# A change to a kernel

A Trainium2 kernel in raw Bass. Each change is traced through the code before it is run; then its result is given, and at the end why.

## The inputs

From the reference program:

~~~python
kernel_name = 'mk_adaln_d1_jaxref_r2_1c199f'
~~~

The reference program's inputs, by name, type and shape:

~~~text
L0_attn_x: float32 [1, 8192, 512]
L0_attn_Wq: float32 [1024, 512]
L0_attn_Wk: float32 [1024, 512]
L0_attn_Wv: float32 [1024, 512]
L0_attn_Wo: float32 [512, 1024]
L0_attn_Wg: float32 [1024, 512]
L0_attn_Wog: float32 [1024, 512]
L0_attn_Wd: float32 [16, 512]
L0_attn_bd: float32 [16]
L0_attn_norm_w: float32 [1024]
L0_ffn_W_r: float32 [512, 512]
L0_ffn_W_k: float32 [512, 512]
L0_ffn_W_v: float32 [512, 512]
L0_ffn_mu_r: float32 [512]
L0_ffn_mu_k: float32 [512]
L0_c: float32 [1, 512]
L0_wmod: float32 [512, 3072]
~~~

## The kernel

This version passes the check below. Parts that the changes do not touch are left out, as marked.

~~~python
from contextlib import ExitStack
import concourse.bass as bass
from concourse import mybir
F32 = mybir.dt.float32
F32R = mybir.dt.float32r
ALU = mybir.AluOpType
ACT = mybir.ActivationFunctionType
P = 128
DM = 512
HID = 1024
H = 16
DH = HID // H
TOK = 8192
CH = 128
NC = 2
T = NC * CH
NT = TOK // T
KD = DM // P
NP = HID // P
# ... lines 20 to 22 left out
def hold(eng, sem, value):
    if isinstance(value, int) and value <= 0:
        return
    eng.wait_ge(sem, value)
def signals(nc, ctx, prefix, names):
    return {n: ctx.enter_context(nc.semaphore(f"{prefix}_{n}")) for n in names.split()}
def three_passes(nc, out, w_hi, w_lo, x_hi, x_lo, first, last):
    nc.tensor.matmul(out, w_hi, x_hi, start=first, stop=False)
    nc.tensor.matmul(out, w_hi, x_lo, start=False, stop=False)
    return nc.tensor.matmul(out, w_lo, x_hi, start=False, stop=last)
def norm_parts(nc, ctx, name, sets):
    n = {"s": signals(nc, ctx, name, "x stats mv var_eps rstd xn")}
    for part, shape in (("x", [P, NC, DM]), ("stats", [P, sets, NC, 6]), ("mv", [P, sets, NC, 2]),
                        ("var_eps", [P, sets, NC]), ("rstd", [P, sets, NC])):
        n[part] = ctx.enter_context(nc.sbuf_tensor(f"{name}_norm_{part}", shape, F32))
    return n
def prepare(nc, t, jobs, name, norm=None, x_first=None, first=None):
    NS, NB = 4, 4
    is_mod = [len(job) == 2 for job in jobs]
    before = lambda flags, n: sum(flags[:n])
    banks_before = lambda n: 4 * (n - before(is_mod, n))
    with ExitStack() as ctx:
        stage = [ctx.enter_context(nc.sbuf_tensor(f"{name}_stage{n}", [P, 4, 512], F32)) for n in range(NS)]
        sums = ctx.enter_context(nc.sbuf_tensor(f"{name}_sums", [P, 2, 512], F32))
        bank = [ctx.enter_context(nc.psum_tensor(f"{name}_ps{n}", [P, 512], F32)) for n in range(NB)]
# ... lines 48 to 50 left out
        loaded = [ctx.enter_context(nc.semaphore(f"{name}_loaded{n}")) for n in range(NS)]
# ... lines 52 to 58 left out
        block = ctx.enter_context(nc.Block())
# ... lines 60 to 143 left out
        def _(dve):
# ... lines 145 to 163 left out
            for n, job in enumerate(jobs):
# ... lines 165 to 182 left out
                if is_mod[n]:
                    m = before(is_mod, n)
                    dve.wait_ge(loaded[n % NS], 16 * (n // NS + 1))
                    for k in range(KD):
                        rows, weight = stage[n % NS][:, k, :], t["silu_c"][:, k:k + 1]
# ... lines 188 to 190 left out
                            nc.vector.tensor_scalar(sums[:, m % 2, :], rows, weight, None, ALU.mult).then_inc(s["sum"], 1)
# ... lines 192 to 202 left out
                for k, (hi, lo, col_scale) in enumerate(job[2]):
                    m = banks_before(n) + k
                    dve.wait_ge(s["hi"], m + 1)
                    if col_scale is None:
                        nc.vector.tensor_tensor(lo, bank[m % NB][:, :], hi.bitcast(F32),
                                                ALU.subtract).then_inc(s["lo"], 1)
                    else:
                        nc.vector.scalar_tensor_tensor(out=lo, in0=bank[m % NB][:, :], scalar=col_scale,
                                                       in1=hi.bitcast(F32), op0=ALU.mult,
                                                       op1=ALU.subtract).then_inc(s["lo"], 1)
                if n == 1 and first:
# ... lines 214 to 217 left out
                    nc.vector.tensor_tensor(t["wd_lo"][:, :, :], wd_t, t["wd_hi"][:, :, :].bitcast(F32), ALU.subtract)
                    vecs = wd_ps[:, KD * H:KD * H + NV]
                    nc.vector.tensor_copy(t["mu"][:, :, :],
                                          vecs[:, 0:2 * KD].rearrange("p (m k) -> p m k", m=2)).then_inc(s["mu"], 1)
# ... lines 222 to 279 stand in the diff
USES += [(kind, b) for b in range(5, NP) for kind in KINDS] + [("v", 4), ("v", 5)]
BY_ACT = [u for u in USES if u[0] != "k"]
NU, NA = len(USES), len(BY_ACT)
# ... lines 283 to 289 stand in the diff
        def ps(name, shape):
            return ctx.enter_context(nc.psum_tensor(name, shape, F32))
        x = norm["x"]
        hT, h_hi, h_lo = h_parts
# ... lines 294 to 316 left out
        m_rows = sb("m_rows", [P, KD, 512])
# ... lines 318 to 324 left out
        psO = [psP[:, :, e, :] for e in range(2)]
        psH = [psP[:, :, 2 + e, :] for e in range(2)]
        psM = psP[:, 1, 2, 0:KD]
        psJ = [ps(f"psJ{n}", [P, 512]) for n in range(2)]
        psT = ps("psT", [P, 2, T])
        psX = ps("psX", [P, 2, NC, P])
        psN = psT[0:2 * NC * H, 0, 0:CH]
        psC = psT[:, 1, NC * H:5 * NC * H]
# ... lines 333 to 346 stand in the diff
                i, u = i - 1, u + NU
                if isinstance(i, int) and i < 0:
                    return
            kind, b = USES[u]
            if kind == "k":
                hold(eng, s["k"], NP * i + b + 1)
# ... lines 353 to 366 left out
        def grow_rows(sp, i, p):
            hold(sp, s["qg"], NP * i + p - 1)
            sp.dma_start(grown[:, p % 2, :],
                         cum_b[i, 1, 2 * p:2 * p + 2, :].unsqueeze(1).to_broadcast([2, DH, T])
                         ).then_inc(grow[p % 2], 16)
        m_buffer = [m_rows, cum_rows[:, :, :, :].rearrange("p a b t -> p a (b t)")]
        m_loaded = [ctx.enter_context(nc.semaphore(f"m_loaded{n}")) for n in range(2)]
        def load_mod(sp, m):
            hold(sp, s["m_sum"], KD * (m - 1))
# ... lines 376 to 390 stand in the diff
                        sp.dma_start(h_v[i, :, part, :, :], h[:, :, :].bitcast(F32)).then_inc(s["h_kept"], 16)
                if not gla and d == 1:
                    for m in range(2, len(MODS)):
                        load_mod(sp, m)
                if prep > 1 and d == (1 if gla else 2):
                    sp.wait_ge(s["xT"], KD * (i + 2))
                    sp.dma_start(x[:, :, :], x_v[i + 2]).then_inc(s["x"], 16)
# ... lines 398 to 400 left out
                if gla and d < 2:
                    for p in (2 * d, 2 * d + 1):
                        spread_rows(sp, j, p + 4)
                if gla and d > 0:
                    store_o(sp, j, 2 * d - 2)
                    store_o(sp, j, 2 * d - 1)
# ... lines 407 to 417 stand in the diff
                sp.wait_ge(s["n_out"], i + 1)
                for b in range(2):
                    sp.dma_start(cum_v[i, :, b, :, :], cum_out[:, b * DH:(b + 1) * DH]).then_inc(s["n_rows"], 16)
# ... lines 421 to 426 left out
        @block.sync
        def _(sp):
            sp.wait_ge(s["xT"], KD)
            sp.dma_start(x[:, :, :], x_v[1]).then_inc(s["x"], 16)
            load_mod(sp, 0)
# ... lines 432 to 446 stand in the diff
            bank = psJ[u % 2]
            evacuated(pe, i, u - 2)
            for k in range(KD):
# ... lines 450 to 455 left out
                if kind == "v":
                    c, at, n = (b // 2, b % 2 * VZ, VZ) if b < 4 else (b - 4, 0, 512)
# ... lines 458 to 463 left out
                if k == 0 and turns_decay:
                    nc.tensor.transpose(psN, w_new[:, 0:2, :].rearrange("p a b -> p (a b)"),
                                        t["ident"][:, :]).then_inc(s["n_turned"], 1)
# ... lines 467 to 473 left out
                    last = nc.tensor.transpose(psX[:, e, c, :], kg[:, 2 * d + e, c * CH:(c + 1) * CH], t["ident"][:, :])
            last.then_inc(s["kT"], 1)
        def turn_x(pe, n, half):
# ... lines 477 to 482 left out
            for k in range(2):
                for c in range(NC):
                    at = (2 * half + k) * P
                    last = nc.tensor.transpose(psT[:, k, c * CH:(c + 1) * CH], x[:, c, at:at + P], t["ident"][:, :])
# ... lines 487 to 520 left out
        def add_kv(pe, d):
            for e in range(2):
                p = 2 * d + e
                for c in range(NC):
                    for b in range(2):
                        for h in range(2):
                            r, rows = slice(h * DH, (h + 1) * DH), slice(b * DH, (b + 1) * DH)
# ... lines 528 to 531 left out
        def scores(pe, d):
            for e in range(2):
                p = 2 * d + e
                for c in range(NC):
                    for b in range(2):
                        for h in range(2):
                            r, rows = slice(h * DH, (h + 1) * DH), slice(b * DH, (b + 1) * DH)
                            at = slice(c * CH + b * DH, c * CH + (b + 1) * DH)
                            last = nc.tensor.matmul(psS[e][rows, h, c * DH:(c + 1) * DH], kg[r, p, at], q[r, p, at],
                                                    start=True, stop=True, tile_position=(h * DH, b * DH))
            last.then_inc(s["score"], 1)
        def finish_mod(pe, m):
            pe.wait_ge(s["m_sum"], KD * (m + 1))
            hold(pe, s["m_out"], m)
            for b in range(KD):
# ... lines 547 to 553 stand in the diff
                behind = (j, d + 1) if gla and d + 1 < ND else (i, 0) if proj and d + 1 == ND else None
                follows = d > 0 or not opens
# ... lines 556 to 559 left out
                if gla and d == 0:
                    project(j, "v", 4, pe)
                    project(j, "v", 5, pe)
                if not gla and 2 * d in MOD_STEPS:
                    finish_mod(pe, MOD_STEPS.index(2 * d))
                if prep and (d == 0 if gla else d in (1, 2)):
                    turn_x(pe, i + 1, 0 if gla else d - 1)
# ... lines 567 to 572 stand in the diff
                    last = nc.tensor.matmul(psC[:, 2 * NC * H:4 * NC * H], t["ones"][:, :],
                                            g_half[:, :, :].rearrange("p b n -> p (b n)"), start=True, stop=True)
                    last.then_inc(s["cum"], 1)
                if proj and (d > 0 or not gla):
                    project(i, "g", 2 * d, pe, ready=ready if gla else None)
                elif gla:
# ... lines 579 to 584 stand in the diff
                        add_held(pe)
                    add_kv(pe, d)
                    scores(pe, d)
                if proj and gla and d == 0:
# ... lines 589 to 599 stand in the diff
                        pe.wait_ge(s["w_new"], i + 1)
# ... lines 601 to 604 left out
                    if not gla and 2 * d + 1 in MOD_STEPS:
# ... lines 606 to 608 left out
                    project(i, "k", 2 * d + 1, pe, turned=behind)
        @block.tensor
        def _(pe):
            turn_x(pe, 0, 0)
            turn_x(pe, 0, 1)
# ... lines 614 to 624 stand in the diff
        def affine_h(act, n, half):
# ... lines 626 to 628 left out
            for k in (2 * half, 2 * half + 1):
                nc.scalar.activation(hT[:, k, :], psT[:, k % 2, :], ACT.Identity, bias=t["mod"][:, SA, k:k + 1],
                                     scale=t["ca1"][:, k:k + 1]).then_inc(s["hT"], 1)
        def round_h(act, i):
            act.wait_ge(s["hT"], KD * (i + 1))
            hold(act, s["proj"], NU * i)
            hold(act, s["h_kept"], 32 * i)
            for k in range(KD):
                nc.scalar.copy(h_hi[:, k, :], hT[:, k, :]).then_inc(s["h_hi"], 1)
        def copy_v(act, i, b):
            bank = psJ[USES.index(("v", b)) % 2]
# ... lines 640 to 649 left out
        def copy_g(act, i, b):
            act.wait_ge(s["proj"], proj_done(i, ("g", b)))
            hold(act, s["k"], NP * i + b - 1)
            nc.scalar.activation(gate[:, b % 2, :], psJ[USES.index(("g", b)) % 2][:, 0:T], ACT.Tanh,
                                 scale=0.5).then_inc(s["by_act"], 1)
# ... lines 655 to 659 left out
        def copy_q(act, i, b):
# ... lines 661 to 663 left out
            nc.scalar.copy(q[:, b, :], psJ[USES.index(("q", b)) % 2][:, 0:T]).then_inc(s["by_act"], 1)
# ... lines 665 to 670 left out
        def keep_state(act, j, d):
            m = ND * j + d
            hold(act, s["gla"], m)
            for e in range(2):
                p = 2 * d + e
                hold(act, s["state"], NP * (j - 1) + p + 1)
                nc.scalar.copy(held[:, e, :], state[:, p, :]).then_inc(s["held"], 1)
        def copy_o(act, j, d):
# ... lines 679 to 686 stand in the diff
            hold(act, s["gla"], n // 2 if isinstance(n, int) else ND * j + p // 2)
            if p == 0:
                act.wait_ge(s["cur"], j + 1)
            for c in range(NC):
                for h in range(2):
# ... lines 692 to 706 stand in the diff
                    keep_state(act, j, d)
                    if d == 0:
                        copy_v(act, j, 5)
                    if d > 0 or not opens:
                        copy_o(act, j if d else j - 1, (d - 1) % ND)
                    if proj and d == 0:
                        copy_g(act, i, 0)
                    decays(act, j, 2 * d)
                if proj:
# ... lines 716 to 726 stand in the diff
                            copy_v(act, i, b)
                    copy_g(act, i, 2 * d + 1)
                    if d == 2:
                        softplus(act, i)
                    copy_q(act, i, 2 * d + 1)
                if prep and d in ((0, 1) if gla else (1, 2)):
                    affine_h(act, i + 1, d if gla else d - 1)
        @block.scalar
        def _(act):
            affine_h(act, 0, 0)
            affine_h(act, 0, 1)
# ... lines 738 to 749 stand in the diff
            for c in range(NC):
# ... lines 751 to 758 left out
            nc.vector.tensor_scalar(var_eps[:, :], mv[:, :, 1], LN_EPS, None, ALU.add).then_inc(s["var_eps"], 1)
        def norm_x(dve, n):
            dve.wait_ge(s["rstd"], n + 1)
            for c in range(NC):
                nc.vector.tensor_scalar(x[:, c, :], x[:, c, :], mv[:, c, 0:1], rstd[:, c:c + 1], ALU.subtract,
                                        ALU.mult).then_inc(s["xn"], 1)
        def rest_h(dve, i, k):
            dve.wait_ge(s["h_hi"], KD * i + k + 1)
            nc.vector.tensor_tensor(h_lo[:, k, :], hT[:, k, :], h_hi[:, k, :].bitcast(F32),
                                    ALU.subtract).then_inc(s["h_lo"], 1)
        def gate_k(dve, i, b):
            dve.wait_ge(s["by_act"], act_done(i, ("g", b)))
# ... lines 771 to 795 left out
        def weigh_mod(dve, m):
            dve.wait_ge(m_loaded[m % 2], 16 * (m // 2 + 1))
            hold(dve, s["m_read"], m)
            for k in range(KD):
                rows, weight = m_buffer[m % 2][:, k, :], t["silu_c"][:, k:k + 1]
                if k == 0:
                    nc.vector.tensor_scalar(m_sums[:, :], rows, weight, None, ALU.mult).then_inc(s["m_sum"], 1)
                else:
                    dve.wait_ge(s["m_sum"], KD * m + k)
                    nc.vector.scalar_tensor_tensor(out=m_sums[:, :], in0=rows, scalar=weight, in1=m_sums[:, :],
                                                   op0=ALU.mult, op1=ALU.add).then_inc(s["m_sum"], 1)
        def keep_mod(dve, m):
# ... lines 808 to 813 left out
            if v in (GA, GB):
# ... lines 815 to 819 left out
                nc.vector.tensor_scalar(sign[:, 3, :], sign[:, 0, :], -1.0, None, ALU.add).then_inc(s["gate"], 1)
                dve.wait_ge(s["gate"], 3 * m + 2)
                nc.vector.tensor_tensor(t["ga" if v == GA else "gb"][:, :], sign[:, 2, :], sign[:, 3, :],
                                        ALU.mult).then_inc(s["gate"], 1)
                dve.wait_ge(s["gate"], 3 * m + 3)
# ... lines 825 to 833 stand in the diff
                p = 2 * d + e
                n = NP * j + p
                dve.wait_ge(s["held"], n + 1)
                for m in range(4):
# ... lines 838 to 841 left out
                    nc.vector.scalar_tensor_tensor(out=into, in0=mid[:, e, m - 1, :] if m else state[:, p, :],
                                                   scalar=w_all[:, c, b, p:p + 1], in1=psK[e][:, b, c, :], op0=ALU.mult,
                                                   op1=ALU.add).then_inc(done, 1)
        def weigh_scores(dve, j, d):
            for e in range(2):
                dve.wait_ge(s["e"], NP * j + 2 * d + e + 1)
                pr = prob[:, e, :, :].rearrange("p (h c) t -> p h (c t)", h=2)
                nc.vector.tensor_tensor(pr, pr, psS[e], ALU.mult).then_inc(s["prob"], 1)
        def add_bias(dve, i):
            dve.wait_ge(s["by_act"], act_done(i, ("v", 3)))
            nc.vector.tensor_tensor(zt[:, 1, :, :], zt[:, 0, :, :],
                                    t["bd"][:, :].unsqueeze(1).to_broadcast([P, NC, H]),
                                    ALU.add).then_inc(s["zb"], 1)
            dve.wait_ge(s["zb"], i + 1)
            nc.vector.scalar_tensor_tensor(out=zt[:, 2, :, :], in0=zt[:, 1, :, :], scalar=-1.0,
                                           in1=zt[:, 1, :, :], op0=ALU.mult, op1=ALU.min).then_inc(s["softin"], 1)
        def log_decay(dve, i):
# ... lines 859 to 862 left out
            for b in range(2):
                rows = slice(b * DH, (b + 1) * DH)
# ... lines 865 to 881 left out
        def dve_first(dve, i):
# ... lines 883 to 886 left out
            for b in range(NP):
# ... lines 888 to 898 left out
                if b == 6:
# ... lines 900 to 906 stand in the diff
                    for k in range(KD):
                        rest_h(dve, i, k)
                if proj and d > 0:
# ... lines 910 to 915 stand in the diff
                    gate_k(dve, i, 2 * d)
                if proj and d == 3:
                    keep_rows(dve, i)
                if d > 0:
                    sum_o(dve, j, d - 1)
                weigh_scores(dve, j, d)
                if prep > 1 and d == 2:
                    norm_stats(dve, i + 2)
                if prep > 1 and d == 3:
                    norm_x(dve, i + 2)
                if proj and d == 2:
                    add_bias(dve, i)
# ... lines 928 to 936 stand in the diff
                gate_k(dve, i, NP - 1)
        @block.vector
        def _(dve):
# ... lines 940 to 942 left out
            for b in range(2):
                rows = slice(b * DH, (b + 1) * DH)
                nc.vector.tensor_scalar(later[rows, :], t["upto"][rows, rows], -1.0, -1.0e30, ALU.add, ALU.mult)
            nc.vector.memset(state[:, :, :], 0.0).then_inc(s["zero"], 1)
# ... lines 947 to 958 stand in the diff
            nc.gpsimd.tensor_tensor(rstd[:, :], var_eps[:, :], t["minus_half"][:, 0:NC], ALU.pow).then_inc(s["rstd"], 1)
        def mask_rows(pool, i, p):
            pool.wait_ge(spread[p % 4], 32 * (NP // 4 * i + p // 4 + 1))
            hold(pool, s["mask"], NP * i + p)
            nc.gpsimd.tensor_tensor(tick[:, 1:2], t["zeros"][:, :], t["zeros"][:, :], ALU.mult)
# ... lines 964 to 976 stand in the diff
                    rsqrt(pool, i + 2)
        @block.gpsimd
        def _(pool):
# ... lines 980 to 991 stand in the diff
        def ps(name, shape):
            return ctx.enter_context(nc.psum_tensor(name, shape, F32))
        h_hi, h_lo = h_next
        sb("o_filler", [P, 80])
        o = sb("o_cols", [P, NP, T])
        og = sb("og", [P, 2, 2, T])
# ... lines 998 to 1019 left out
        psT = ps("psT2", [P, KD, T])
# ... lines 1021 to 1032 left out
        block = ctx.enter_context(nc.Block())
# ... lines 1034 to 1041 left out
        def sp_tile(sp, i, att, ffn, prep):
            j = i - 1
            if att:
                hold(sp, s["keep"], i)
                sp.dma_start(x1[:, :, :], x_v[i]).then_inc(s["xb"], 16)
            if prep:
                sp.wait_ge(s["og"], 4 * (i + 1))
                load_h(sp, i + 1)
            if prep:
                sp.wait_ge(s["zl"], 4 * (i + 1))
                load_o(sp, i + 1)
            if ffn:
                for c in range(NC):
                    sp.wait_ge(s["fin"], NC * j + c + 1)
                    sp.dma_start(out_v[j, :, c, :], r[:, c, :]).then_inc(s["store"], 16)
# ... lines 1057 to 1066 left out
        def turn(pe, src, sem):
            for k in range(KD):
                for c in range(NC):
                    last = nc.tensor.transpose(psT[:, k, c * CH:(c + 1) * CH], src[:, c, k * P:(k + 1) * P],
                                               t["ident"][:, :])
                last.then_inc(sem, 1)
        def rows_product(bank, a_hi, a_lo, w, c, half, blocks, ready=()):
# ... lines 1074 to 1085 left out
        def pe_end(pe, j):
            pe.wait_ge(s["xr"], j + 1)
            pe.wait_ge(s["relu"], KD * j)
            for c in range(NC):
                rows_product(psW[c], *rows_end, W["r"], c, 0, KD).then_inc(s["rr"], 1)
# ... lines 1091 to 1099 left out
            for c in range(NC):
                ready = [(k, pe, s["ka"], KD * j + k + 1) for k in range(KD)]
                rows_product(psR[c], *acts_end, W["v2"], c, 0, KD, ready if c == 0 else ()).then_inc(s["kv"], 1)
        def pe_tile(pe, i, att, ffn, prep, behind=False):
# ... lines 1104 to 1109 stand in the diff
                    if n < 2:
                        hold(pe, s["relu"], KD * (i - 1))
                    else:
                        pe.wait_ge(s["sg"], 4 * i + n - 1)
                    for b in range(2 * n, 2 * n + 2):
                        for k in range(KD):
                            wh, wl = (a[:, k, b * P:(b + 1) * P] for a in W["og"])
                            last = three_passes(nc, psG[n % 2][:, b % 2 * T:(b % 2 + 1) * T], wh, wl, h_hi[:, k, :],
                                                h_lo[:, k, :], k == 0, k == KD - 1)
                    last.then_inc(s["og"], 1)
            if ffn and behind:
                turn_x2(pe, j)
            if att:
                pe.wait_ge(s["sum1"], i + 1)
                hold(pe, s["fin1"], NC * j)
                for c in range(NC):
                    last = nc.tensor.matmul(psR[0][:, c:c + 1], sq[:, 0, c * CH:(c + 1) * CH], t["ones"][:, 0:1],
# ... lines 1127 to 1136 stand in the diff
                hold(pe, s["fin1"], NC * j)
                for c in range(NC):
                    rows_product(psR[c], ra_hi, ra_lo, W["r"], c, 0, KD).then_inc(s["rr"], 1)
            if att and not prep:
                turn_x2(pe, i)
            if ffn:
                pe.wait_ge(s["xk"], j + 1)
                pe.wait_ge(s["x1"], NC * (i + 1) if att else NC * i)
# ... lines 1145 to 1152 left out
                for c in range(NC):
                    ready = [(k, pe, s["ka"], KD * j + k + 1) for k in range(KD)]
                    rows_product(psR[c], ra_hi, ra_lo, W["v2"], c, 0, KD, ready if c == 0 else ()).then_inc(s["kv"], 1)
        @block.tensor
        def _(pe):
# ... lines 1158 to 1163 left out
        def act_tile(act, i, att, ffn, prep):
# ... lines 1165 to 1317 left out
                nc.vector.tensor_copy(h2[:, :, 0:1], h2[:, :, T:T + 1]).then_inc(s["last"], 1)
# ... lines 1319 to 1357 left out
        def pool_tile(pool, i, att, ffn, prep):
            if att:
                pool.wait_ge(s["sq"], 2 * (i + 1))
                nc.gpsimd.tensor_tensor(sq[:, 0:4, :], sq[:, 0:4, :], sq[:, 4:8, :], ALU.add).then_inc(s["sum4"], 1)
                pool.wait_ge(s["sum4"], i + 1)
                nc.gpsimd.tensor_tensor(sq[:, 0:2, :], sq[:, 0:2, :], sq[:, 2:4, :], ALU.add).then_inc(s["sum2"], 1)
                pool.wait_ge(s["sum2"], i + 1)
                nc.gpsimd.tensor_tensor(sq[:, 0, :], sq[:, 0, :], sq[:, 1, :], ALU.add).then_inc(s["sum1"], 1)
                rsqrt(pool, 1, i, s["ve3"], s["rstd3"])
                rsqrt(pool, 0, i, s["ve2"], s["rstd2"])
# ... lines 1368 to 1374 left out
def adaln_gla_block(nc, x, wq, wk, wv, wo, wg, wog, wd, bd, norm_w, w_r, w_k, w_v, mu_r, mu_k, c, wmod, out):
    o_dram = nc.dram_tensor("o_dram", (NT, P, NP, T), F32).ap()
    x_v = x.rearrange("a (i c p) d -> (a i) p c d", c=NC, p=CH)
    out_v = out.rearrange("a (i c p) d -> (a i) p c d", c=NC, p=CH)
    cum_dram = nc.dram_tensor("cum_dram", (NT, 2 * H, T), F32).ap()
    cum_v = cum_dram.rearrange("i (a c) (b d t) -> i a b c d t", c=1, b=2, d=NC)
    cum_b = cum_dram.rearrange("i (a h) t -> i a h t", a=2)
    h_dram = nc.dram_tensor("h_dram", (NT, P, 2, KD * T), F32).ap()
    h_v = h_dram.rearrange("i p a (k t) -> i p a k t", k=KD)
    o_v = o_dram.rearrange("i p b (c t) -> i p b c t", c=NC)
    with ExitStack() as ctx:
        t = {}
        for name, shape, dt in (
            ("ones", [P, P], F32), ("ident", [P, P], F32), ("upto", [P, P], F32), ("after", [P, P], F32),
            ("zeros", [P, 1], F32), ("minus_half", [P, 4], F32), ("bd", [P, H], F32),
            ("mu", [P, 2, KD], F32), ("one_minus_mu", [P, 2, KD], F32), ("norm_w", [P, NP], F32),
            ("silu_c", [P, KD], F32), ("mod", [P, 6, KD], F32), ("ca1", [P, KD], F32), ("cb1", [P, KD], F32),
            ("ga", [P, KD], F32), ("gb", [P, KD], F32),
# ... lines 1393 to 1396 left out
        wmod_v = wmod.rearrange("(p t) (v n) -> v p t n", t=KD, v=6)
        def pair(ctx2, name, blocks, width):
            return [ctx2.enter_context(nc.sbuf_tensor(f"w_{name}_{part}", [P, blocks, width], F32R))
                    for part in ("hi", "lo")]
        def rows(w, n):
            return w.rearrange("(n r p) d -> n p r d", r=4, p=P)[n]
        with ExitStack() as first:
            W = {name: pair(first, name, KD, HID) for name in "qgk"}
            W["v0"] = pair(first, "v0", KD, 512 + H)
            norm = norm_parts(nc, first, "an", 1)
            first.enter_context(nc.sbuf_tensor("a_filler", [P, 8], F32))
            W["v1"] = pair(first, "v1", KD, 512)
            t["wd_hi"], t["wd_lo"] = (a[:, :, 512:512 + H] for a in W["v0"])
            h_parts = [first.enter_context(nc.sbuf_tensor(name, [P, KD, T], dt))
                       for name, dt in (("hT", F32), ("h_hi", F32R), ("h_lo", F32R))]
            jobs = []
            for name, w in (("q", wq), ("g", wg), ("k", wk), ("v", wv)):
                for n in range(2):
                    half = t["half"][:, 0:1] if name == "k" else None
                    into, at = (W[f"v{n}"], 0) if name == "v" else (W[name], n * 512)
                    cols = [(*(a[:, k, at:at + 512] for a in into), half) for k in range(KD)]
                    jobs.append((rows(w, n), None, cols))
                if name == "g":
                    jobs += [(wmod_v[v], v) for v in (SA, CA)]
            prepare(nc, t, jobs, "p", norm, x_v[0], small)
        with ExitStack() as second:
# ... lines 1423 to 1446 stand in the diff
def kernel(**inputs):
    import numpy as _np
# ... lines 1449 to 1453 left out
    for name in _INS:
        a = _np.ascontiguousarray(inputs[name])
        arrays[f"in_{name}_dram"] = a
        args.append(nc.dram_tensor(f"in_{name}_dram", a.shape, _mybir.dt.from_np(a.dtype), kind="ExternalInput").ap())
# ... lines 1458 to 1461 left out
~~~

## The check

Each version is built for the chip and then run in the instruction-level simulator with its race detector on. The run must end, and the outputs must be finite and agree with the reference within bounds. A version can fail by a data race, a semaphore race, a deadlock, NaN or inf, wrong values, a read of memory that it has not written, or a refusal by the build. The simulator fills memory that was never written with NaN and refuses most reads of bytes that still belong to an earlier tile. The race detector takes semaphore waits and drains, with what follows from them, as order. Queue order serves between TensorE's matmuls and transposes, except in the row-tile case below; on another engine it does not order a compute instruction's write after an earlier compute instruction's read, whatever the distance. It also counts as data races, when nothing orders them, two engines on one PSUM bank and 32-partition quadrant, reads included; two matmuls from different row tiles of one tiling mode into one bank and quadrant; and two Pool instructions in which different Q7 cores both read or both write the same 16 partitions, the cores being counted from each operand's start partition. A wait on an engine's compute instruction covers its earlier compute instructions. Most reads of SBUF or PSUM bytes last written under another tensor's name are refused, padding included.

## Change 1, to the kernel above

~~~diff
--- before.py
+++ after.py
@@ -222,58 +222,6 @@
                     nc.vector.tensor_copy(t["norm_w"][:, :], vecs[:, 2 * KD:])
                     dve.wait_ge(s["mu"], 1)
                     nc.vector.tensor_scalar(t["one_minus_mu"][:, :, :], t["mu"][:, :, :], -1.0, 1.0, ALU.mult, ALU.add)
-def weight_steps(nc, t, jobs, s, loaded, stage, scaled, bank):
-    NS, NB = len(stage), len(bank)
-    scales = [job[1] is not None for job in jobs]
-    scaled_before = lambda n: sum(scales[:n])
-    def load(eng, n):
-        if n >= NS and scales[n - NS]:
-            eng.wait_ge(s["scaled"], scaled_before(n - NS + 1))
-        elif n >= NS:
-            eng.wait_ge(s["read"], n - NS + 1)
-        eng.dma_start(stage[n % NS][:, :, :], jobs[n][0]).then_inc(loaded[n % NS], 16)
-    def scale(pool, n):
-        earlier = [m for m in range(n) if scales[m]]
-        pool.wait_ge(loaded[n % NS], 16 * (n // NS + 1))
-        if earlier:
-            pool.wait_ge(s["read"], earlier[-1] + 1)
-        for r in range(4):
-            last = nc.gpsimd.tensor_scalar(scaled[:, r, :], stage[n % NS][:, r, :], jobs[n][1][:, r:r + 1],
-                                           1.0, ALU.mult, ALU.mult)
-        last.then_inc(s["scaled"], 1)
-    def turn(pe, n):
-        if scales[n]:
-            pe.wait_ge(s["scaled"], scaled_before(n + 1))
-        else:
-            pe.wait_ge(loaded[n % NS], 16 * (n // NS + 1))
-        src = scaled if scales[n] else stage[n % NS]
-        for k in range(4):
-            hold(pe, s["lo"], 4 * n + k - NB + 1)
-            for r in range(4):
-                last = nc.tensor.transpose(bank[(4 * n + k) % NB][:, r * P:(r + 1) * P], src[:, r, k * P:(k + 1) * P],
-                                           t["ident"][:, :])
-            last.then_inc(s["turned" if k < 3 else "read"], 1)
-    def round_hi(act, n):
-        for k, (hi, _, col_scale) in enumerate(jobs[n][2]):
-            src = bank[(4 * n + k) % NB]
-            if k < 3:
-                act.wait_ge(s["turned"], 3 * n + k + 1)
-            else:
-                act.wait_ge(s["read"], n + 1)
-            if col_scale is None:
-                nc.scalar.copy(hi, src[:, :]).then_inc(s["hi"], 1)
-            else:
-                nc.scalar.activation(hi, src[:, :], ACT.Copy, scale=col_scale).then_inc(s["hi"], 1)
-    def rest_lo(dve, n):
-        for k, (hi, lo, col_scale) in enumerate(jobs[n][2]):
-            src = bank[(4 * n + k) % NB]
-            dve.wait_ge(s["hi"], 4 * n + k + 1)
-            if col_scale is None:
-                nc.vector.tensor_tensor(lo, src[:, :], hi.bitcast(F32), ALU.subtract).then_inc(s["lo"], 1)
-            else:
-                nc.vector.scalar_tensor_tensor(out=lo, in0=src[:, :], scalar=col_scale, in1=hi.bitcast(F32),
-                                               op0=ALU.mult, op1=ALU.subtract).then_inc(s["lo"], 1)
-    return load, scale, turn, round_hi, rest_lo
 KINDS = "gqk"
 VZ = (512 + H) // 2
 USES = [(kind, b) for b in range(5) for kind in KINDS] + [("v", b) for b in range(4)]
@@ -283,7 +231,7 @@
 ND = NP // 2
 MODS = (GA, GB, SB, CB)
 MOD_STEPS = (1, 2, 4, 6)
-def attention_pass(nc, t, W, norm, h_parts, next_jobs, stage, h_next, h_loaded, wmod_v, x_v, o_v, h_v, cum_v, cum_b):
+def attention_pass(nc, t, W, norm, h_parts, chunks, w_loads, h_next, h_loaded, wmod_v, x_v, o_v, h_v, cum_v, cum_b):
     with ExitStack() as ctx:
         def sb(name, shape, dt=F32):
             return ctx.enter_context(nc.sbuf_tensor(name, shape, dt))
@@ -333,14 +281,15 @@
         s = signals(nc, ctx, "a", "xT hT h_hi h_lo h_kept zb softin e1 l soft g_raw cum w_new n_turned n_out n_rows "
                  "m_sum m_read m_out gate cur proj by_act k e mask score prob kT kw inc mid state held qg gla o_part o zero")
         s.update(norm["s"])
-        store = [ctx.enter_context(nc.semaphore(f"a_store{n}")) for n in range(2)]
+        store = [ctx.enter_context(nc.semaphore(f"a_store{n}")) for n in range(4)]
         spread = [ctx.enter_context(nc.semaphore(f"a_spread{n}")) for n in range(4)]
         grow = [ctx.enter_context(nc.semaphore(f"a_grow{n}")) for n in range(2)]
-        w_bank = [psJ[0], psJ[1], psT[:, :, :].rearrange("p k t -> p (k t)")]
-        load_w, scale_w, turn_w, round_w, rest_w = weight_steps(
-            nc, t, next_jobs, signals(nc, ctx, "w", "turned hi lo scaled read"),
-            [ctx.enter_context(nc.semaphore(f"w_loaded{n}")) for n in range(len(stage))], stage, m_rows, w_bank)
-        NW = len(next_jobs)
+        w_bank = psT[:, :, :].rearrange("p k t -> p (k t)")
+        w_raw = m_rows[:, 0, :].rearrange("p (r d) -> p r d", r=4)
+        w_hi, w_lo = (m_rows[:, n, :] for n in (2, 3))
+        o_buffer = [o, m_rows[:, 1, :].rearrange("p (e h t) -> p e h t", e=2, h=NC)]
+        s.update({f"w_{n}": sem for n, sem in signals(nc, ctx, "w", "raw scaled turned hi lo kept").items()})
+        scaled_before = lambda n: sum(chunk[1] is not None for chunk in chunks[:n])
         block = ctx.enter_context(nc.Block())
         def evacuated(eng, i, u):
             if u < 0:
@@ -376,15 +325,22 @@
             sp.dma_start(m_buffer[m % 2][:, :, :], wmod_v[MODS[m]]).then_inc(m_loaded[m % 2], 16)
         def store_o(sp, j, p):
             sp.wait_ge(s["o"], NP * j + p + 1)
-            sp.dma_start(o_v[j, :, p, :, :], o[:, p % 2, :, :]).then_inc(store[p % 2], 16)
-        def sp_tile(sp, i, gla, proj, prep, opens=False):
+            sp.dma_start(o_v[j, :, p, :, :], o_buffer[p // 2 % 2][:, p % 2, :, :]).then_inc(store[p % 4], 16)
+        def load_chunk(sp, n):
+            hold(sp, s["w_turned"], n)
+            sp.dma_start(w_raw, chunks[n][0]).then_inc(s["w_raw"], 16)
+        def keep_chunk(sp, n):
+            sp.wait_ge(s["w_lo"], n + 1)
+            for part, rows in enumerate((w_hi, w_lo)):
+                sp.dma_start(chunks[n][2][part], rows).then_inc(s["w_kept"], 16)
+        def sp_tile(sp, i, gla, proj, prep, opens=False, chunk=None):
             j = i - 1
             for d in range(ND):
                 if not proj and d == 0:
                     sp.wait_ge(s["proj"], NU * NT)
                     sp.wait_ge(s["h_kept"], 32 * NT)
-                    load_w(sp, 0)
-                    load_w(sp, 1)
+                    for part, h in enumerate(h_next):
+                        sp.dma_start(h[:, :, :].bitcast(F32), h_v[0, :, part, :, :]).then_inc(h_loaded, 16)
                 if proj and d == 0:
                     sp.wait_ge(s["h_lo"], KD * (i + 1))
                     for part, h in enumerate((h_hi, h_lo)):
@@ -407,11 +363,10 @@
                 elif gla and not opens:
                     store_o(sp, j - 1, NP - 2)
                     store_o(sp, j - 1, NP - 1)
-                if not proj and d == 0:
-                    load_w(sp, 2)
-                if not proj and d == 3:
-                    for part, h in enumerate(h_next):
-                        sp.dma_start(h[:, :, :].bitcast(F32), h_v[0, :, part, :, :]).then_inc(h_loaded, 16)
+                if chunk is not None and d == 0:
+                    load_chunk(sp, chunk)
+                if chunk is not None and d == 2:
+                    keep_chunk(sp, chunk)
             if not gla:
                 sp.wait_ge(s["m_sum"], KD * len(MODS))
             if proj:
@@ -432,15 +387,15 @@
             load_mod(sp, 1)
             sp_tile(sp, 0, False, True, 2)
             sp_tile(sp, 1, True, True, 2, True)
-            with sp.Fori(2, NT - 2) as i:
-                sp_tile(sp, i, True, True, 2)
+            for i in range(2, NT - 2):
+                sp_tile(sp, i, True, True, 2, False, i - 2)
             sp_tile(sp, NT - 2, True, True, 1)
             sp_tile(sp, NT - 1, True, True, 0)
             sp_tile(sp, NT, True, False, 0)
             store_o(sp, NT - 1, NP - 2)
             store_o(sp, NT - 1, NP - 1)
-            for n in range(2):
-                sp.wait_ge(store[n], 16 * NP // 2 * NT)
+            for n in range(4):
+                sp.wait_ge(store[n], 16 * ND // 2 * NT)
             sp.wait_ge(s["h_kept"], 32 * NT)
         def project(i, kind, b, pe, turns_decay=False, ready=None, turned=None):
             u = USES.index((kind, b))
@@ -547,7 +502,15 @@
                 last = nc.tensor.matmul(psM[:, b:b + 1], m_sums[:, b * P:(b + 1) * P], t["ones"][:, 0:1],
                                         start=True, stop=True)
             last.then_inc(s["m_read"], 1)
-        def pe_tile(pe, i, gla, proj, prep, opens=False):
+        def turn_chunk(pe, i, n):
+            if chunks[n][1] is not None:
+                pe.wait_ge(s["w_scaled"], scaled_before(n + 1))
+            pe.wait_ge(s["w_raw"], 16 * (n + 1))
+            pe.wait_ge(s["hT"], KD * (i + 2))
+            for r in range(4):
+                last = nc.tensor.transpose(w_bank[:, r * P:(r + 1) * P], w_raw[:, r, :], t["ident"][:, :])
+            last.then_inc(s["w_turned"], 1)
+        def pe_tile(pe, i, gla, proj, prep, opens=False, chunk=None):
             j = i - 1
             for d in range(ND):
                 m = ND * j + d
@@ -567,6 +530,8 @@
                 if proj and d == 3:
                     pe.wait_ge(s["g_raw"], i + 1)
                     pe.wait_ge(s["hT"], KD * (i + 2 if prep else i + 1))
+                    if chunk is not None:
+                        pe.wait_ge(s["w_lo"], chunk + 1)
                     for n3, side in enumerate(("upto", "after")):
                         nc.tensor.matmul(psC[:, n3 * NC * H:(n3 + 1) * NC * H], t[side][:, :], g_raw[:, :],
                                          start=True, stop=True)
@@ -579,6 +544,8 @@
                     ready()
                 if prep and gla and d == 1:
                     turn_x(pe, i + 1, 1)
+                if chunk is not None and d == 2:
+                    turn_chunk(pe, i, chunk)
                 if gla:
                     if follows:
                         weigh_v(pe, (d - 1) % ND)
@@ -589,11 +556,6 @@
                     project(i, "g", 0, pe)
                 if behind and not proj:
                     turn_k(pe, *behind)
-                if not proj and d == 1:
-                    pe.wait_ge(s["by_act"], NA * NT)
-                if not proj and d > 0:
-                    turn_w(pe, 2 * d - 2)
-                    turn_w(pe, 2 * d - 1)
                 if proj:
                     project(i, "q", 2 * d, pe)
                     if d == 3:
@@ -614,11 +576,10 @@
             pe_tile(pe, 0, False, True, 2)
             pe_tile(pe, 1, True, True, 2, True)
             for i in range(2, NT - 2):
-                pe_tile(pe, i, True, True, 2)
+                pe_tile(pe, i, True, True, 2, False, i - 2)
             pe_tile(pe, NT - 2, True, True, 1)
             pe_tile(pe, NT - 1, True, True, 0)
             pe_tile(pe, NT, True, False, 0)
-            turn_w(pe, NW - 1)
             o_ready(pe, ND * NT - 1)
             weigh_v(pe, ND - 1)
             add_held(pe)
@@ -679,8 +640,19 @@
             m = ND * j + d
             act.wait_ge(s["gla"], m + 1)
             for e in range(2):
-                hold(act, store[e], 16 * m)
-                nc.scalar.copy(o[:, e, :, :], psH[e]).then_inc(s["o_part"], 1)
+                hold(act, store[m % 2 * 2 + e], 16 * (m // 2))
+                nc.scalar.copy(o_buffer[d % 2][:, e, :, :], psH[e]).then_inc(s["o_part"], 1)
+        def round_chunk(act, n):
+            act.wait_ge(s["w_turned"], n + 1)
+            hold(act, s["w_kept"], 32 * n)
+            if chunks[n][3] is None:
+                nc.scalar.copy(w_hi.bitcast(F32R), w_bank).then_inc(s["w_hi"], 1)
+            else:
+                nc.scalar.activation(w_hi.bitcast(F32R), w_bank, ACT.Copy, scale=chunks[n][3]).then_inc(s["w_hi"], 1)
+        def load_weight(act, n):
+            dst, src, loaded = w_loads[n]
+            for part in range(2):
+                act.dma_start(dst[part][:, :, :].bitcast(F32), src[part]).then_inc(loaded, 16)
         def decays(act, j, p):
             n, e = NP * j + p, p % 2
             act.wait_ge(s["mask"], n + 1)
@@ -692,15 +664,22 @@
                     last = nc.scalar.activation(prob[:, e, 2 * h + c, :], rows_of(p)[:, h, c * DH:(c + 1) * DH], ACT.Exp,
                                                 bias=w_cur[:, 0, c, 2 * p + h:2 * p + h + 1], scale=-1.0)
             last.then_inc(s["e"], 1)
-        def act_tile(act, i, gla, proj, prep, opens=False):
+        def act_tile(act, i, gla, proj, prep, opens=False, chunk=None):
             j = i - 1
             for d in range(ND):
+                if not proj and d == 0:
+                    act.wait_ge(s["proj"], NU * NT)
+                    act.wait_ge(s["h_kept"], 32 * NT)
+                    act.wait_ge(s["w_kept"], 32 * len(chunks))
+                    load_weight(act, 0)
                 if proj and d == 0:
                     round_h(act, i)
                 if proj and d == 3:
                     turn_decay(act, i)
                 if proj and (d > 0 or not gla):
                     copy_g(act, i, 2 * d)
+                if chunk is not None and d == 2:
+                    round_chunk(act, chunk)
                 if gla:
                     if d == 0:
                         copy_v(act, j, 4)
@@ -716,11 +695,8 @@
                     copy_q(act, i, 2 * d)
                 if gla:
                     decays(act, j, 2 * d + 1)
-                if not proj and d > 0:
-                    for n in (2 * d - 2, 2 * d - 1):
-                        round_w(act, n)
-                        if n + len(stage) < NW:
-                            load_w(act, n + len(stage))
+                if not proj:
+                    load_weight(act, d + 1)
                 if proj:
                     if d == 2:
                         for b in range(4):
@@ -738,12 +714,11 @@
             act.wait_ge(s["zero"], 1)
             act_tile(act, 0, False, True, 2)
             act_tile(act, 1, True, True, 2, True)
-            with act.Fori(2, NT - 2) as i:
-                act_tile(act, i, True, True, 2)
+            for i in range(2, NT - 2):
+                act_tile(act, i, True, True, 2, False, i - 2)
             act_tile(act, NT - 2, True, True, 1)
             act_tile(act, NT - 1, True, True, 0)
             act_tile(act, NT, True, False, 0)
-            round_w(act, NW - 1)
             copy_o(act, NT - 1, ND - 1)
         def norm_stats(dve, n):
             dve.wait_ge(s["x"], 16 * (n + 1))
@@ -825,9 +800,16 @@
         def sum_o(dve, j, d):
             dve.wait_ge(s["o_part"], NP * j + 2 * d + 2)
             for e in range(2):
-                nc.vector.tensor_tensor(o[:, e, :, :].rearrange("p h (b t) -> p h b t", b=2),
-                                        o[:, e, :, :].rearrange("p h (b t) -> p h b t", b=2),
-                                        psO[e].rearrange("p b (h t) -> p h b t", h=2), ALU.add).then_inc(s["o"], 1)
+                both = o_buffer[d % 2][:, e, :, :].rearrange("p h (b t) -> p h b t", b=2)
+                nc.vector.tensor_tensor(both, both, psO[e].rearrange("p b (h t) -> p h b t", h=2),
+                                        ALU.add).then_inc(s["o"], 1)
+        def rest_chunk(dve, n):
+            dve.wait_ge(s["w_hi"], n + 1)
+            if chunks[n][3] is None:
+                nc.vector.tensor_tensor(w_lo.bitcast(F32R), w_bank, w_hi, ALU.subtract).then_inc(s["w_lo"], 1)
+            else:
+                nc.vector.scalar_tensor_tensor(out=w_lo.bitcast(F32R), in0=w_bank, scalar=chunks[n][3], in1=w_hi,
+                                               op0=ALU.mult, op1=ALU.subtract).then_inc(s["w_lo"], 1)
         def grow_state(dve, j, d):
             dve.wait_ge(s["score"], ND * j + d + 1)
             for e in range(2):
@@ -900,7 +882,7 @@
                     keep_rows(dve, i)
             next_decay(dve, i)
             weigh_k(dve, i, 0)
-        def dve_tile(dve, i, proj, prep, opens=False):
+        def dve_tile(dve, i, proj, prep, opens=False, chunk=None):
             j = i - 1
             for d in range(ND):
                 if proj and d == 0:
@@ -910,6 +892,8 @@
                     gate_k(dve, i, 2 * d - 1)
                 grow_q(dve, j, d)
                 grow_state(dve, j, d)
+                if chunk is not None and d == 2:
+                    rest_chunk(dve, chunk)
                 if d == 0 and not opens:
                     sum_o(dve, j - 1, ND - 1)
                 if proj:
@@ -928,9 +912,6 @@
                     log_decay(dve, i)
                 if d + 1 < ND:
                     weigh_k(dve, j, d + 1)
-                if not proj and d > 0:
-                    rest_w(dve, 2 * d - 2)
-                    rest_w(dve, 2 * d - 1)
             if proj:
                 next_decay(dve, i)
                 weigh_k(dve, i, 0)
@@ -947,12 +928,11 @@
             dve.wait_ge(s["zero"], 1)
             dve_first(dve, 0)
             dve_tile(dve, 1, True, 2, True)
-            with dve.Fori(2, NT - 2) as i:
-                dve_tile(dve, i, True, 2)
+            for i in range(2, NT - 2):
+                dve_tile(dve, i, True, 2, False, i - 2)
             dve_tile(dve, NT - 2, True, 1)
             dve_tile(dve, NT - 1, True, 0)
             dve_tile(dve, NT, False, 0)
-            rest_w(dve, NW - 1)
             sum_o(dve, NT - 1, ND - 1)
         def rsqrt(pool, n):
             pool.wait_ge(s["var_eps"], n + 1)
@@ -964,13 +944,19 @@
             rows = rows_of(p).rearrange("p h (c t) -> p h c t", c=NC)
             nc.gpsimd.tensor_tensor(rows, rows, later[:, :].unsqueeze(1).unsqueeze(1).to_broadcast([P, 2, NC, DH]),
                                     ALU.add).then_inc(s["mask"], 1)
-        def pool_tile(pool, i, gla, proj, prep):
+        def scale_chunk(pool, n):
+            pool.wait_ge(s["w_raw"], 16 * (n + 1))
+            for r in range(4):
+                last = nc.gpsimd.tensor_scalar(w_raw[:, r, :], w_raw[:, r, :], chunks[n][1][:, r:r + 1],
+                                               1.0, ALU.mult, ALU.mult)
+            last.then_inc(s["w_scaled"], 1)
+        def pool_tile(pool, i, gla, proj, prep, chunk=None):
             j = i - 1
             for p in range(NP):
                 if gla:
                     mask_rows(pool, j, p)
-                if not proj and 1 <= p <= NW and next_jobs[p - 1][1] is not None:
-                    scale_w(pool, p - 1)
+                if chunk is not None and p == 1 and chunks[chunk][1] is not None:
+                    scale_chunk(pool, chunk)
                 if p == 0 and not gla:
                     rsqrt(pool, i + 1)
                 if p == 5 and prep > 1:
@@ -980,12 +966,12 @@
             pool.wait_ge(s["zero"], 1)
             pool_tile(pool, 0, False, True, 2)
             pool_tile(pool, 1, True, True, 2)
-            with pool.Fori(2, NT - 2) as i:
-                pool_tile(pool, i, True, True, 2)
+            for i in range(2, NT - 2):
+                pool_tile(pool, i, True, True, 2, i - 2)
             pool_tile(pool, NT - 2, True, True, 1)
             pool_tile(pool, NT - 1, True, True, 0)
             pool_tile(pool, NT, True, False, 0)
-def output_pass(nc, t, W, h_next, h_loaded, x_v, o_v, h_v, out_v):
+def output_pass(nc, t, W, w_loaded, h_next, h_loaded, x_v, o_v, h_v, out_v):
     with ExitStack() as ctx:
         def sb(name, shape, dt=F32):
             return ctx.enter_context(nc.sbuf_tensor(name, shape, dt))
@@ -1104,6 +1090,8 @@
             j = i - 1
             if ffn and not behind:
                 turn_x2(pe, j)
+            if att and not ffn:
+                pe.wait_ge(w_loaded["og"], 32)
             if att:
                 pe.wait_ge(s["hl"], 32 * (i + 1))
                 for n in range(4):
@@ -1127,10 +1115,15 @@
                                             start=True, stop=True)
                 last.then_inc(s["ss"], 1)
                 hold(pe, s["relu"], KD * j)
+                if not ffn:
+                    pe.wait_ge(w_loaded["o"], 32)
                 for c in range(NC):
                     ready = [(2 * n, pe, s["zl"], 4 * i + n + 1) for n in range(4)]
                     rows_product(psW[c], z_hi, z_lo, W["o"], c, 0, NP, ready if c == 0 else ()).then_inc(s["wo"], 1)
             if ffn:
+                if behind:
+                    for name in ("r", "k2", "v2"):
+                        pe.wait_ge(w_loaded[name], 32)
                 pe.wait_ge(s["xr"], j + 1)
                 if att:
                     pe.wait_ge(s["ve3"], i + 1)
@@ -1423,24 +1416,27 @@
             W2 = {"og": pair(second, "og", KD, HID), "o": pair(second, "o", NP, DM)}
             for name in ("r", "k2", "v2"):
                 W2[name] = pair(second, name, KD, DM)
-            cols = {name: [(*(a[:, k, :] for a in W2[name]), None) for k in range(KD)] for name in ("r", "k2", "v2")}
-            og, o = [], []
+            w_dram = {name: nc.dram_tensor(f"w_{name}_dram", (2, *W2[name][0].shape), F32).ap() for name in W2}
+            def parts(name, block, at):
+                return [w_dram[name][part][:, block, at:at + 512] for part in range(2)]
+            def columns(src, k):
+                return src[:, :, k * P:(k + 1) * P]
+            chunks = [(columns(rows(wog, n), k), None, parts("og", k, n * 512), None) for n in range(2) for k in range(KD)]
             for n in range(2):
-                og.append((rows(wog, n), None, [(*(a[:, k, n * 512:(n + 1) * 512] for a in W2["og"]), None)
-                                                for k in range(KD)]))
-                o.append((wo.rearrange("(r p) (n d) -> n p r d", p=P, n=2)[n], t["ga"],
-                          [(*(a[:, 4 * n + k, :] for a in W2["o"]), t["norm_w"][:, 4 * n + k:4 * n + k + 1])
-                           for k in range(4)]))
-            jobs = [og[0], o[0], og[1], o[1], (rows(w_r, 0), None, cols["r"]), (rows(w_v, 0), t["gb"], cols["v2"]),
-                    (rows(w_k, 0), None, cols["k2"])]
+                halves = wo.rearrange("(r p) (n d) -> n p r d", p=P, n=2)[n]
+                chunks += [(columns(halves, k), t["ga"], parts("o", 4 * n + k, 0), t["norm_w"][:, 4 * n + k:4 * n + k + 1])
+                           for k in range(KD)]
+            for name, w, scale in (("r", w_r, None), ("k2", w_k, None), ("v2", w_v, t["gb"])):
+                chunks += [(columns(rows(w, 0), k), scale, parts(name, k, 0), None) for k in range(KD)]
+            w_loaded = {name: second.enter_context(nc.semaphore(f"w_{name}_loaded")) for name in W2}
+            w_loads = [(W2[name], w_dram[name], w_loaded[name]) for name in ("og", "o", "r", "k2", "v2")]
             second.enter_context(nc.sbuf_tensor("h_filler", [P, 48], F32))
             h_next = [second.enter_context(nc.sbuf_tensor(name, [P, KD, T], F32R)) for name in ("h_hi2", "h_lo2")]
             h_loaded = second.enter_context(nc.semaphore("h_loaded"))
             with ExitStack() as between:
-                stage = [between.enter_context(nc.sbuf_tensor(f"w_stage{n}", [P, 4, 512], F32)) for n in range(3)]
-                between.enter_context(nc.sbuf_tensor("w_filler", [P, 128], F32))
-                attention_pass(nc, t, W, norm, h_parts, jobs, stage, h_next, h_loaded, wmod_v, x_v, o_v, h_v, cum_v, cum_b)
-            output_pass(nc, t, W2, h_next, h_loaded, x_v, o_v, h_v, out_v)
+                between.enter_context(nc.sbuf_tensor("w_gap", [P, 3 * 4 * 512 + 128], F32))
+                attention_pass(nc, t, W, norm, h_parts, chunks, w_loads, h_next, h_loaded, wmod_v, x_v, o_v, h_v, cum_v, cum_b)
+            output_pass(nc, t, W2, w_loaded, h_next, h_loaded, x_v, o_v, h_v, out_v)
 _INS = ["L0_attn_x", "L0_attn_Wq", "L0_attn_Wk", "L0_attn_Wv", "L0_attn_Wo", "L0_attn_Wg", "L0_attn_Wog", "L0_attn_Wd",
         "L0_attn_bd", "L0_attn_norm_w", "L0_ffn_W_r", "L0_ffn_W_k", "L0_ffn_W_v", "L0_ffn_mu_r", "L0_ffn_mu_k", "L0_c",
         "L0_wmod"]
~~~

### Trace

1. The diff, hunk by hunk.
 - `weight_steps` is removed. `attention_pass` now takes `chunks, w_loads` in place of `next_jobs, stage`.
 - There are four `store` semaphores. `w_bank` is psT only; `w_raw`, `w_hi`, `w_lo` and `o_buffer[1]` are slices 0, 2, 3 and 1 of `m_rows`. Six `w_*` semaphores are added.
 - SP gets `load_chunk` at d 0 and `keep_chunk` at d 2, and h_next is loaded at d 0 of tile NT. Each `Fori` becomes a Python range.
 - PE gets `turn_chunk` at d 2 and a `w_lo` wait at d 3. `turn_w` goes.
 - ACT gets `round_chunk` and `load_weight`, and `copy_o` alternates buffers.
 - DVE gets `rest_chunk`; Pool gets `scale_chunk`.
 - `output_pass` gets waits on `w_loaded`. The caller gets `w_dram`, `chunks` and `w_gap`.

2. Chunk count. og gives 2*4 = 8, o gives 8, and r, k2, v2 give 12, so 28 in all. `range(2, NT - 2)` is tiles 2..29, chunks 0..27. Every chunk is handled once.

3. Chunk contents. `columns(rows(wog, n), k)` is [128, 4, 128], the shape of `w_raw`. Transposing `w_raw[:, r, :]` into `w_bank[:, r * P:(r + 1) * P]` gives input block k by output rows r, stored at `parts("og", k, n * 512)`, the placement of the old job. For wo, `t["ga"][:, r:r+1]` scales output feature r*128+p before the turn, and norm_w column 4n+k scales the input partition after it. v2 carries gb. Tuple positions 1, 2, 3 match their uses. The values agree.

4. `w_raw`. The DMA for chunk n waits `w_turned` >= n. Pool waits `w_raw` 16*(n+1), scales in place and increments `w_scaled`. PE waits for `scaled_before(n + 1)` and for `w_raw`. At n = 8 that is w_scaled 1 and w_raw 144, and at n = 27 it is 12 and 448 (8 for o, 4 for v2). Does Pool see `ga`? DVE writes it in tile 0, and Pool's later `rsqrt` waits on a `var_eps` that DVE increments afterwards. Ordered.

5. psT. Is it free at d 2? `turn_chunk` waits `hT` >= KD*(i+2), all four affine reads for tile i+1. Chunk 0, i = 2: 16. ACT then reads after `w_turned`, DVE after `w_hi`, and PE waits `w_lo >= chunk + 1` before `psC` at d 3; psN's transpose follows the `w_new` wait, later still. The three engines take the bank in turn, so there is no collision.

6. `w_hi` and `w_lo`. ACT holds `w_kept` 32*n before writing `w_hi`, and DVE's write of `w_lo` follows `w_hi`, so it inherits that wait. The two DMAs of keep n are the only ones in flight on `w_kept`, and the full sum is waited for. `rest_chunk` has one PSUM input and one SBUF input, output F32R in SBUF, which is legal. DMA of rounded data through a F32 view also matches how h is handled.

7. `o_buffer`. m = 4j+d, so m%2 = d%2. `copy_o` uses store[2*(d%2)+e], and `store_o` uses p%4 = 2*(d%2)+e. Before m = 6, the earlier stores on that semaphore are m = 0, 2, 4: 3 = 6//2. The last value is 64 stores, and `16 * ND // 2 * NT` = 1024 = 16*64. The shape is 512 elements as [2, 2, 128], as `o_v` wants.

8. Does the looser store wait lose an order? `copy_o(m)` formerly followed store m-1, hence `sum_o(m-1)`. psO and psH share psP's banks, so ACT reading psH while DVE reads psO would collide. But `copy_o(m)` waits `gla` m+1, which PE raises only after overwriting psO for m, and that overwrite already had to follow `sum_o(m-1)`. `o_ready` is left out, but the removed store wait came later than the PE write and could not have supplied that order.

9. `m_rows` against the modulations. m = 2 is the last to use `m_rows`, read by DVE in tile 0. `finish_mod` makes PE wait on `m_sum`. ACT's first write to slice 1 is in tile 1, d 2, after `gla` 2 from PE. SP waits `m_sum` 16 before tile 1. Closed.

10. Cycles in a middle tile.
 - At d 2 PE does g4, then `turn_chunk`, which needs SP's d 0 load and ACT's d 1 affine. ACT's `round_chunk` needs that turn and, from chunk 1 on, `w_kept` 32*n. DVE's `rest_chunk` follows `grow_state`, whose scores come later on PE but need nothing from `rest_chunk`.
 - SP's `keep_chunk` comes after spread and stores; `rest_chunk` needs nothing that SP issues later in the printed lines. Lines 398 to 400 are left out.
 - Pool waits for `w_raw` at p 1, after `mask_rows(1)`. SP may hold p+4 spreads behind rows 0 and 1, and both masks precede Pool's wait. The last-tile o stores before `load_chunk` need DVE `sum_o` and ACT `copy_o`, neither of which waits for this tile's `decays`. No cycle.

11. ACT in tile NT starts with `act.wait_ge(s["proj"], NU * NT)`, ahead of its own `copy_v(act, j, 4)`. Does PE need that copy to finish? `evacuated(pe, i, u - 2)`: v4 is NU-2, needing q7; v5 is NU-1, needing k7. q7 is copied by ACT at the end of tile NT-1, k7 by DVE's final `gate_k`. Neither is `copy_v(4)`. The count is reached and ACT goes on.

12. W2 aliases the freed W bytes. q, g, k occupy 98304 bytes and v0 runs to 115200; og, o, r, k2, v2 end at 114688. All of these W bytes are read by PE projections, complete at proj NU*NT. `w_kept` 32*28 = 896 orders the DRAM reads after their writes.

13. The earlier h_next load. After 192 filler bytes h_next spans roughly 114880 to 123072, over v0's tail, norm x, the statistics and part of v1. Weight reads end with proj. Norm x was last read by `turn_x` in tile NT-2, earlier in PE order; mv, rstd and var_eps are consumed before the x that it turns. `w_gap` is 3*2048+128 floats, equal to the removed stages and filler, so the other addresses keep their separation.

14. Output pass. Each weight gets two DMAs, and PE waits 32. The og and o waits sit in the first tile (`att and not ffn`). The r, k2, v2 waits need `behind` true on the first ffn tile; the calls, lines 1158 to 1163, are left out. Earlier ffn work in that tile is only `turn_x2`, which reads no weight. This is a link not confirmed by a printed line.

15. Signatures: Pool's sixth argument and DVE's sixth are `chunk`, and both calls match. `i` is now an int everywhere in `attention_pass`, as tiles 0, 1 and NT already were.

16. Weighing. No printed line gives a fault. The riskiest new access is the psT chunk transpose shared by PE, ACT and DVE, closed by `pe.wait_ge(s["hT"], KD * (i + 2))` and `pe.wait_ge(s["w_lo"], chunk + 1)`. The residual doubt is the `behind` guard, which would be a data race on W2 if misplaced. The forecast is a pass.

Verdict before the run: it passes the check (chance of passing: 84 in 100).

### Result

The version passed the check. It also gave the right result on a Trainium2 chip.

## Why change 1 passed

A near version failed with a semaphore race:

~~~text
SemaphoreRace: Activation (I-26466) waits for semaphore $170 a_store0 >= 16, which can be met by SP (I-528) (incremented it to 16) and also by SP (I-536) (incremented it to 32): on hardware the wait may pass after either.
~~~

From that version to this one:

~~~diff
--- before.py
+++ after.py
@@ -282,5 +282,5 @@
                  "m_sum m_read m_out gate cur proj by_act k e mask score prob kT kw inc mid state held qg gla o_part o zero")
         s.update(norm["s"])
-        store = [ctx.enter_context(nc.semaphore(f"a_store{n}")) for n in range(2)]
+        store = [ctx.enter_context(nc.semaphore(f"a_store{n}")) for n in range(4)]
         spread = [ctx.enter_context(nc.semaphore(f"a_spread{n}")) for n in range(4)]
         grow = [ctx.enter_context(nc.semaphore(f"a_grow{n}")) for n in range(2)]
@@ -326,5 +326,5 @@
         def store_o(sp, j, p):
             sp.wait_ge(s["o"], NP * j + p + 1)
-            sp.dma_start(o_v[j, :, p, :, :], o_buffer[p // 2 % 2][:, p % 2, :, :]).then_inc(store[p % 2], 16)
+            sp.dma_start(o_v[j, :, p, :, :], o_buffer[p // 2 % 2][:, p % 2, :, :]).then_inc(store[p % 4], 16)
         def load_chunk(sp, n):
             hold(sp, s["w_turned"], n)
@@ -395,6 +395,6 @@
             store_o(sp, NT - 1, NP - 2)
             store_o(sp, NT - 1, NP - 1)
-            for n in range(2):
-                sp.wait_ge(store[n], 16 * NP // 2 * NT)
+            for n in range(4):
+                sp.wait_ge(store[n], 16 * ND // 2 * NT)
             sp.wait_ge(s["h_kept"], 32 * NT)
         def project(i, kind, b, pe, turns_decay=False, ready=None, turned=None):
@@ -641,5 +641,5 @@
             act.wait_ge(s["gla"], m + 1)
             for e in range(2):
-                hold(act, store[e], 16 * (m - 1))
+                hold(act, store[m % 2 * 2 + e], 16 * (m // 2))
                 nc.scalar.copy(o_buffer[d % 2][:, e, :, :], psH[e]).then_inc(s["o_part"], 1)
         def round_chunk(act, n):
~~~

The riskiest place is ACT's reuse of the two output buffers. `copy_o` must know that the store made two steps earlier from the same buffer has landed, while the other buffer's store may still be in flight.

Here `store[p % 4]` gives each buffer and half its own semaphore. `hold(act, store[m % 2 * 2 + e], 16 * (m // 2))` asks for the full sum of every store issued on it so far. The next store on it waits for `s["o"]`, which DVE raises after this very copy, so no other increment can meet the wait.

The near version kept `store[e]` and `16 * (m - 1)`. At m = 2 that is 16, while the stores of m = 0 and m = 1 both increment `a_store0`, to 16 and 32. The message names this: the wait for `a_store0 >= 16` can be met by I-528 and also by I-536.

The message gives the rule that a wait must not be meetable by different increments. The DMA page of the Trainium skill gives the cause: a DMA's 16 increments come from engines that finish independently, so two DMAs in flight on one semaphore can fill each other's count. That near version on the chip was not run.

The trace in hindsight. Step 7 decided it: semaphore 2*(d%2)+e, stores m = 0, 2, 4 before m = 6, and 6//2 = 3, so each wait is the full sum. The recount also gives 64 stores and 1024 at the end. Step 16 ranks the psT hand-over as riskiest, while the near failure lies in the store waits.

Steps 8 (`o_ready`), 10 (left-out SP lines) and 14 (the `behind` calls) rested on lines not printed, as did the tile-0 write of `ga` in step 4. The pass settles these doubts for the simulator, and the chip run gave the right result.

To carry over. When a buffer written out by DMA is doubled and the reuse wait is loosened by one step, check that each increment on its semaphore that a wait does not count is ordered after the wait or after the increments that the wait counts. If the other buffer's DMA increments the same semaphore, is not counted by the wait and is ordered after neither, the wait is a semaphore race, and giving each buffer its own cures it.
